# A change to a kernel

A Trainium2 kernel in raw Bass. Each change is traced through the code before it is run; then its result is given, and at the end why.

## The inputs

The reference program's inputs, by name, type and shape:

~~~text
L0_attn_x: float32 [4, 1024, 128]
L0_attn_Wq: float32 [128, 128]
L0_attn_bq: float32 [128]
L0_attn_Wk: float32 [128, 128]
L0_attn_bk: float32 [128]
L0_attn_Wv: float32 [128, 128]
L0_attn_bv: float32 [128]
L0_attn_Wo: float32 [128, 128]
L0_attn_bo: float32 [128]
L0_attn_layerscale: float32 [128]
L0_ffn_gate_w: float32 [8, 128]
L0_ffn_expert_bias: float32 [8]
L0_ffn_w_up: float32 [8, 512, 128]
L0_ffn_w_down: float32 [8, 128, 512]
~~~

## The kernel

This version passes the check below. Parts that the changes do not touch are left out, as marked.

~~~python
from contextlib import ExitStack
import numpy as np
import concourse.bass as bass
from concourse import mybir
F32 = mybir.dt.float32
F32R = mybir.dt.float32r
I32 = mybir.dt.int32
U32 = mybir.dt.uint32
ALU = mybir.AluOpType
ACT = mybir.ActivationFunctionType
AX = mybir.AxisListType
P = 128
LN_EPS = 1e-5
GATE_EPS = 1e-6
class Count:
    def __init__(self, sem):
        self.sem, self.n = sem, 0
    def up(self, ins):
        self.n += 1
        ins.then_inc(self.sem, 1)
    def settle(self, eng, ins):
        self.up(ins)
        eng.wait_ge(self.sem, self.n)
def build_program(nc, x, Wq, bq, Wk, bk, Wv, bv, Wo, bo, layerscale, gate_w, expert_bias, w_up, w_down, out):
    B, S, D = x.shape
    E, I, _ = w_up.shape
    assert D == P and S % 512 == 0 and I == 512
    BT = S // P
    NT = B * BT
    HALVES = 2
    HT = NT // HALVES
# ... lines 32 to 39 stand in the diff
    LOG_S = float(np.log(np.float32(S)))
    K_SCALE = float(1.0 / np.sqrt(np.float32(D)))
    xs = [nc.dram_tensor(f"sorted_x{h}", [FT * P, D], F32, kind="Internal").ap() for h in range(HALVES)]
    ys = [nc.dram_tensor(f"sorted_y{h}", [FT * P, D], F32, kind="Internal").ap() for h in range(HALVES)]
    x_t = x.rearrange("b (t p) d -> p (b t) d", p=P)
    out_t = out.rearrange("b (t p) d -> p (b t) d", p=P)
    with ExitStack() as ctx:
        def sb(name, shape, dt=F32):
            return ctx.enter_context(nc.sbuf_tensor(name, shape, dt))
        def sem(name):
            return ctx.enter_context(nc.semaphore(name))
        X = sb("X", [P, NT, D])
        XN2 = sb("XN2", [P, NT, D])
        wup_hi = sb("wup_hi", [P, E * I], F32R)
        wup_lo = sb("wup_lo", [P, E * I], F32R)
        wdn = sb("wdn", [P, E * IC * 2 * D], F32R)
# ... lines 56 to 59 left out
        w_o = sb("w_o", [P, P])
        b_row = sb("b_row", [P, 6, P])
# ... lines 62 to 65 left out
        ident = sb("ident", [P, P])
        ones = sb("ones", [P, P])
        before = sb("before", [P, P])
        zeros = sb("zeros", [P, 2, D])
        neg_log_s = sb("neg_log_s", [P, 1])
        xn = sb("xn", [P, BT, D])
# ... lines 72 to 76 left out
        QK = sb("QK", [P, BT, 2, P])
        V = sb("V", [P, 2, BT, D])
        probs = sb("probs", [P, 2, S])
# ... lines 80 to 86 stand in the diff
        mv_n = sb("mv_n", [P, BT, 2])
        ss_qk = sb("ss_qk", [P, 2, BT])
        ss_p = sb("ss_p", [P, BT])
        r_x = sb("r_x", [P, BT])
# ... lines 91 to 96 stand in the diff
        thr = sb("thr", [P, HT])
        tix = sb("tix", [P, FT])
        m1 = sb("m1", [P, HT])
# ... lines 100 to 114 left out
        exf = sb("exf", [P, FT])
        exp_packed = sb("exp_packed", [P, FT])
        experts = sb("experts", [P, HALVES, FT], I32)
# ... lines 118 to 140 stand in the diff
        up_loaded = [sem(f"up_loaded{i}") for i in range(2)]
        dn_loaded = [sem(f"dn_loaded{i}") for i in range(2)]
        cleared = sem("cleared")
# ... lines 144 to 147 left out
        act_drained = sem("act_drained")
        dve_drained = sem("dve_drained")
        scores_done = sem("scores_done")
        probs_ready = sem("probs_ready")
        pv_done = sem("pv_done")
        oT_ready = sem("oT_ready")
# ... lines 154 to 164 left out
        xn2_ready = sem("xn2_ready")
        exp_in = sem("exp_in")
        exp_out = sem("exp_out")
# ... lines 168 to 174 stand in the diff
        up_done = sem("up_done")
        hid_ready = sem("hid_ready")
        hT_done = sem("hT_done")
        hhi_ready = sem("hhi_ready")
# ... lines 179 to 203 stand in the diff
        NJ = B * BT
        for J in range(NJ):
            b, j = divmod(J, BT)
# ... lines 207 to 212 left out
            if b > HB and (b - 1) % HB == 0 and j == 1:
                plan.append(("step", J, ("rt", (b - 1) // HB - 1, 0)))
# ... lines 215 to 223 stand in the diff
        number = {s: n for n, s in enumerate(steps)}
        act_at, dve_at, na, nd = {}, {}, 0, 0
# ... lines 226 to 235 left out
        def _(sp):
# ... lines 237 to 243 left out
            for b in range(1, B):
                sp.dma_start(X[:, b * BT:(b + 1) * BT, :], x_t[:, b * BT:(b + 1) * BT, :]).then_inc(x_loaded[b], 16)
            sp.wait_ge(consts, 4)
            for h in range(HALVES):
                sp.dma_start(xs[h].rearrange("(p r) d -> p r d", p=P), zeros[:, 0:1, :].to_broadcast([P, FT, D])).then_inc(cleared, 16)
            for e in range(E):
                if e >= 2:
# ... lines 251 to 281 stand in the diff
        def _(pool):
            own = Count(s_pool)
# ... lines 284 to 297 left out
            def rsqrt(dst, src, scale, n):
                own.settle(pool, pool.tensor_scalar(nv[:, 0:n], src, scale, LN_EPS, ALU.mult, ALU.add))
                own.settle(pool, pool.tensor_scalar(dst.bitcast(I32), nv[:, 0:n].bitcast(I32), -0.5, float(0x5f3759df), ALU.mult, ALU.add))
                own.settle(pool, pool.tensor_scalar(nh[:, 0:n], nv[:, 0:n], -0.5, None, ALU.mult))
                for _ in range(3):
                    own.settle(pool, pool.tensor_tensor(ntm[:, 0:n], dst, nh[:, 0:n], ALU.mult))
                    own.settle(pool, pool.tensor_tensor(ntm[:, 0:n], dst, ntm[:, 0:n], ALU.mult))
                    own.settle(pool, pool.tensor_scalar(ntm[:, 0:n], ntm[:, 0:n], 1.5, None, ALU.add))
                    own.settle(pool, pool.tensor_tensor(dst, dst, ntm[:, 0:n], ALU.mult))
# ... lines 307 to 322 left out
            def scatter(h, t_from, t_to):
                if t_from == 0:
                    if h == 0:
                        pool.wait_ge(cleared, 16 * HALVES)
                    pool.wait_ge(xn2_ready, (h + 1) * HB)
                    pool.wait_ge(routed, h + 1)
                for t in range(t_from, t_to):
                    for k in range(TOPK):
                        pool.indirect_dma_start(xs[h][:, :], bass.IndirectOffsetOnAxis(ap=slots[:, h, k, t:t + 1], axis=0),
                                                XN2[:, h * HT + t, :], None).then_inc(scattered[h], 16)
# ... lines 333 to 343 stand in the diff
                                                bass.IndirectOffsetOnAxis(ap=slots[:, h, k, g * BT % HT + t:g * BT % HT + t + 1], axis=0)
                                                ).then_inc(gathered[g], 16)
# ... lines 346 to 348 left out
            for b in range(B):
# ... lines 350 to 359 left out
                if b == B - 1:
                    scatter(0, 3, HT)
# ... lines 362 to 369 stand in the diff
            def act_step(s):
                kind, b, g = s
                W = bank(s)
# ... lines 373 to 386 left out
                elif kind == "wd":
                    act.activation(wdn_parts(b)[:, :, 0, :], W.rearrange("p (c h) -> p c h", h=D), ACT.Copy).then_inc(act_drained, 1)
# ... lines 389 to 391 left out
            def scale_q(b):
                act.wait_ge(rk_ready, b + 1)
# ... lines 394 to 399 stand in the diff
                if what == "scores":
                    b, j = divmod(J, BT)
                    if J == 0:
                        act.wait_ge(consts, 4)
                    act.wait_ge(scores_done, J + 1)
                    if J >= 2:
                        act.wait_ge(pv_done, J - 1)
                    act.activation(probs[:, J % 2, :], psS[:, J % 2, :], ACT.Sigmoid, bias=neg_log_s[:, 0:1],
                                   scale=K_SCALE).then_inc(probs_ready, 1)
                elif what == "pv":
                    if J % BT == BT - 1:
                        act.wait_ge(pv_done, J + 1)
# ... lines 412 to 458 stand in the diff
            def split3(dst, lhs, rhs, start=True, stop=True):
                pe.matmul(dst, lhs[0], rhs[0], start=True, stop=False)
                pe.matmul(dst, lhs[0], rhs[1], start=False, stop=False)
                return pe.matmul(dst, lhs[1], rhs[0], start=False, stop=True)
            def pe_step(s):
                kind, b, g = s
                W = bank(s)
                if number[s] >= 2:
                    last = steps[number[s] - 2]
# ... lines 468 to 535 left out
            def pv(J):
                b, j = divmod(J, BT)
                pe.wait_ge(probs_ready, J + 1)
                if j == 0 and b > 0:
                    pe.wait_ge(oT_ready, b)
                for g in range(QG):
# ... lines 542 to 613 stand in the diff
            def stats(dst_mv, src, base_t):
                for t in range(BT):
                    ins = dve.bn_stats(bst[:, t, :], src[:, base_t + t, :])
                own.settle(dve, ins)
                for t in range(BT):
                    ins = dve.bn_aggr(dst_mv[:, t, :], bst[:, t, :])
                return ins
# ... lines 621 to 641 left out
            def centre(dst, src, i, width=P):
                own.settle(dve, dve.tensor_reduce(wsum[:, i:i + 1], src, AX.X, ALU.add))
                own.settle(dve, dve.tensor_scalar(wsum[:, i:i + 1], wsum[:, i:i + 1], -1.0 / P, None, ALU.mult))
                ins = dve.tensor_scalar(dst, src, wsum[:, i:i + 1], None, ALU.add)
                return ins
            def dve_step(s):
                kind, b, g = s
                W = bank(s)
# ... lines 650 to 652 left out
                if "A" in READERS[kind]:
                    dve.wait_ge(act_drained, act_at[s])
                cols = slice(g * 512, (g + 1) * 512)
                if kind == "wa":
                    dve.wait_ge(row_loaded, 16 * 6)
# ... lines 658 to 667 stand in the diff
                    own.settle(dve, centre(b_row[:, 1, :], b_row[:, 1, :], 5))
                    dve.engine_nop().then_inc(weights_ready, 1)
                    return
                if kind == "gt":
                    dve.tensor_copy(gate_T[:, :], W[:, 0:E]).then_inc(dve_drained, 1)
                elif kind == "qkv":
                    if g == 0 and b > 0:
                        dve.wait_ge(step_done, number[("kT", b - 1, 1)] + 1)
                        dve.wait_ge(rk_ready, b)
                        if b >= 2:
                            dve.wait_ge(pv_done, BT * (b - 1))
                    dve.tensor_tensor(QK[:, g, :, :], W[:, 0:2 * P].rearrange("p (a d) -> p a d", a=2), b_row[:, 0:2, :], ALU.add)
# ... lines 680 to 688 stand in the diff
                                      ).then_inc(dve_drained, 1)
                elif kind == "kT":
                    dve.tensor_tensor(kT_lo[:, b % 2, cols], W, kT_hi[:, b % 2, cols].bitcast(F32), ALU.subtract
                                      ).then_inc(dve_drained, 1)
                elif kind == "wd":
                    dve.tensor_tensor(wdn_parts(b)[:, :, 1, :], W.rearrange("p (c h) -> p c h", h=D), wdn_parts(b)[:, :, 0, :].bitcast(F32),
                                      ALU.subtract).then_inc(dve_drained, 1)
                elif kind == "wu":
                    e = slice(b * I, (b + 1) * I)
                    dve.tensor_tensor(wup_lo[:, e], W, wup_hi[:, e].bitcast(F32), ALU.subtract).then_inc(dve_drained, 1)
                elif kind == "pj":
                    bias = b_row[:, 3:4, :].to_broadcast([P, GT, D])
                    ins = dve.tensor_tensor(proj[:, g * GT:(g + 1) * GT, :], W.rearrange("p (t d) -> p t d", d=D), bias, ALU.add)
# ... lines 702 to 710 stand in the diff
                    ins = dve.tensor_tensor(L[:, b * BT:(b + 1) * BT, :], W[:, 0:BT * E].rearrange("p (t e) -> p t e", e=E), bias, ALU.add)
                    ins.then_inc(dve_drained, 1)
                    dve.wait_ge(dve_drained, dve_at[s])
# ... lines 714 to 716 left out
            def residual(b):
                dve.wait_ge(rp_ready, b + 1)
                for t in range(BT):
                    T = b * BT + t
                    ins = dve.scalar_tensor_tensor(out=X[:, T, :], in0=proj[:, t, :], scalar=r_p[:, t:t + 1], in1=X[:, T, :],
# ... lines 722 to 753 left out
            def route_slots(h, W):
# ... lines 755 to 767 left out
                own.settle(dve, dve.tensor_tensor(ext[:, :, :], endt[:, :].unsqueeze(1).to_broadcast([P, FT, E]),
                                                  tix[:, :].unsqueeze(2).to_broadcast([P, FT, E]), ALU.is_le))
# ... lines 770 to 777 stand in the diff
                own.settle(dve, dve.tensor_tensor(ra[:, :, :], ra[:, :, :], incl[:, :, :].rearrange("p e t -> p t e"), ALU.add))
                own.settle(dve, dve.tensor_tensor(ra[:, :, :], ra[:, :, :], over_t(base[:, :]), ALU.add))
                for k in range(TOPK):
                    own.settle(dve, dve.tensor_tensor(rb[:, :, :], ra[:, :, :], oh[k][:, :, :], ALU.mult))
# ... lines 782 to 787 stand in the diff
                if s is not None and s[0] == "nT" and s[2] == 0:
                    norm_n(s[1])
# ... lines 790 to 800 left out
                        residual(s[1])
                if what == "scores" and J % BT == 3 and J // BT + 2 < B:
# ... lines 803 to 879 stand in the diff
    import numpy as _np
    import concourse.bacc as _bacc
# ... lines 882 to 885 left out
    for name in _INS:
        a = _np.ascontiguousarray(inputs[name])
        arrays[f"in_{name}_dram"] = a
        args.append(nc.dram_tensor(f"in_{name}_dram", a.shape, _mybir.dt.from_np(a.dtype), kind="ExternalInput").ap())
    shape = inputs['L0_attn_x'].shape
    args.append(nc.dram_tensor("out_0_dram", shape, _mybir.dt.float32, kind="ExternalOutput").ap())
# ... lines 892 to 894 left out
~~~

## The check

Each version is built for the chip and then run in the instruction-level simulator with its race detector on. The run must end, and the outputs must be finite and agree with the reference within bounds. A version can fail by a data race, a semaphore race, a deadlock, NaN or inf, wrong values, a read of memory that it has not written, or a refusal by the build. The simulator fills memory that was never written with NaN and refuses most reads of bytes that still belong to an earlier tile. The race detector takes semaphore waits and drains, with what follows from them, as order. Queue order serves between TensorE's matmuls and transposes, except in the row-tile case below; on another engine it does not order a compute instruction's write after an earlier compute instruction's read, whatever the distance. It also counts as data races, when nothing orders them, two engines on one PSUM bank and 32-partition quadrant, reads included; two matmuls from different row tiles of one tiling mode into one bank and quadrant; and two Pool instructions in which different Q7 cores both read or both write the same 16 partitions, the cores being counted from each operand's start partition. A wait on an engine's compute instruction covers its earlier compute instructions. Most reads of SBUF or PSUM bytes last written under another tensor's name are refused, padding included.

## Change 1, to the kernel above

~~~diff
--- before.py
+++ after.py
@@ -32,8 +32,12 @@
     HB = B // HALVES
     TOPK = 2
     FT = (HT * P * TOPK + E * (P - 1)) // P
-    LOOPS = (FT - 4) // 2
-    AHEAD = 6
+    STEPS = FT + 3
+    PEEL = (13, 5)
+    UNROLL = 4
+    FINAL_FROM = 17
+    LOOPS = [(FT - 6 - PEEL[0]) // UNROLL, (FINAL_FROM - PEEL[1]) // UNROLL]
+    PACK = UNROLL + 3
     IC = I // P
     QG = S // 512
     GT = 512 // P
@@ -80,7 +84,7 @@
         oT = sb("oT", [P, S])
         proj = sb("proj", [P, BT, D])
         xn2T = xnT
-        scrap = sb("scrap", [P, P])
+        scrap = sb("scrap", [P, GT, P])
         L = sb("L", [P, NT, E])
         bst = sb("bst", [P, BT, 6])
         mv_x = sb("mv_x", [P, BT, 2])
@@ -91,6 +95,8 @@
         r_qk = sb("r_qk", [P, 2, BT])
         r_p = sb("r_p", [P, BT])
         r_n = sb("r_n", [P, BT])
+        mv_f = sb("mv_f", [P, BT, 2])
+        r_f = sb("r_f", [P, 2, BT])
         nv, nh, ntm = (sb(n, [P, 2 * BT]) for n in ("newton_v", "newton_h", "newton_t"))
         desc = sb("desc", [P, E])
         seg = sb("seg", [P, E * HT])
@@ -118,23 +124,23 @@
         gates = sb("gates", [P, HALVES, TOPK, HT])
         slots_f = sb("slots_f", [P, HT])
         slots = sb("slots", [P, HALVES, TOPK, HT], U32)
-        xin = sb("xin", [P, 2, D])
+        xin = sb("xin", [P, 4, D])
         xT_hi = sb("xT_hi", [P, 2, P], F32R)
         xT_lo = sb("xT_lo", [P, 2, P], F32R)
         hid = probs[:, 0, :].rearrange("p (a i) -> p a i", a=2)
         hT_hi = kT_hi[:, 0, :].rearrange("p (a i) -> p a i", a=2)
         hT_lo = kT_lo[:, 0, :].rearrange("p (a i) -> p a i", a=2)
-        yo = sb("yo", [P, 2, D])
+        yo = sb("yo", [P, 4, D])
         G = [QK, V[:, :, :, :].rearrange("p a t d -> p (a t d)").rearrange("p (t k d) -> p t k d", k=TOPK, d=D)]
         fo = proj
-        fz = oT[:, :].rearrange("p (t d) -> p t d", d=D)
+        fz = [oT[:, :].rearrange("p (t d) -> p t d", d=D), xn[:, :, :]]
         psS = ctx.enter_context(nc.psum_tensor("psS", [P, 2, S], F32))
         psO = ctx.enter_context(nc.psum_tensor("psO", [P, S], F32))
         psW = ctx.enter_context(nc.psum_tensor("psW", [P, 2, 512], F32))
         psU = psS[:, 0, :].rearrange("p (a n) -> p a n", a=2)
         psH = psS[:, 1, :].rearrange("p (a n) -> p a n", a=2)
-        psX = psO[:, :].rearrange("p (a n) -> p a n", a=2)
-        psY = psW
+        psX = psO[:, 0:P]
+        psY = psO[:, 512:512 + 2 * D]
         x_loaded = [sem(f"x_loaded{b}") for b in range(B)]
         w_loaded = sem("w_loaded")
         row_loaded = sem("row_loaded")
@@ -168,7 +174,7 @@
         chosen_ready = sem("chosen_ready")
         routed = sem("routed")
         scattered = [sem(f"scattered{h}") for h in range(HALVES)]
-        xin_loaded = [sem(f"xin_loaded{i}") for i in range(2)]
+        xin_loaded = [sem(f"xin_loaded{i}") for i in range(4)]
         xT_done = sem("xT_done")
         xhi_ready = sem("xhi_ready")
         xlo_ready = sem("xlo_ready")
@@ -179,25 +185,27 @@
         hlo_ready = sem("hlo_ready")
         down_done = sem("down_done")
         yo_ready = sem("yo_ready")
-        y_stored = [sem(f"y_stored{i}") for i in range(2)]
+        y_stored = [sem(f"y_stored{i}") for i in range(4)]
         gathered = [sem(f"gathered{g}") for g in range(NT // BT)]
         mixed0 = sem("mixed0")
-        f_in = sem("f_in")
-        f_norm = sem("f_norm")
-        g_free = sem("g_free")
+        mixed = sem("mixed")
+        f_stats = sem("f_stats")
+        rf_ready = sem("rf_ready")
+        f_scaled = sem("f_scaled")
+        f_added = sem("f_added")
         final_ready = sem("final_ready")
         stored = [sem(f"stored{g}") for g in range(NT // BT)]
         s_dve, s_act, s_pool = sem("dve_own"), sem("act_own"), sem("pool_own")
         def front(b):
-            return {0: [("xT", b, 0), ("xT", b, 1)],
-                    1: [("qkv", b, 0), ("qkv", b, 1)], 2: [("qkv", b, 2), ("qkv", b, 3)],
-                    3: [("qkv", b, 4), ("qkv", b, 5)], 4: [("qkv", b, 6), ("qkv", b, 7)],
-                    6: [("qT", b, 0), ("kT", b, 0)], 7: [("qT", b, 1), ("kT", b, 1)]}
+            return {0: [("xT", b, 0), ("xT", b, 1)], 1: [("qkv", b, t) for t in range(0, 3)],
+                    2: [("qkv", b, t) for t in range(3, 6)], 3: [("qkv", b, t) for t in range(6, BT)],
+                    5: [("qT", b, 0), ("kT", b, 0)], 6: [("qT", b, 1), ("kT", b, 1)]}
         def back(b):
-            return {2: [("pj", b, 0), ("pj", b, 1)], 5: [("nT", b, 0), ("nT", b, 1)], 6: [("lg", b, 0)]}
+            return {1: [("pj", b, 0)], 2: [("pj", b, 1)], 5: [("nT", b, 0)], 6: [("nT", b, 1)], 7: [("lg", b, 0)]}
         def weights_of(J):
-            e, odd = J // 4, J % 4
-            return [("wu", e, 0)] if odd == 1 else [("wd", e, 0)] if odd == 3 else []
+            b, j = divmod(J, BT)
+            n = {0: 0, 3: 1, 4: 2, 7: 3}.get(j)
+            return [] if n is None else [("wu" if n % 2 == 0 else "wd", 2 * b + n // 2, 0)]
         plan = [("setup", -1, s) for s in (("wa", 0, 0), ("gt", 0, 0))]
         for s in range(8):
             plan += [("step", -1, st) for st in front(0).get(s, [])]
@@ -215,9 +223,20 @@
             if J > 0:
                 plan.append(("pv", J - 1, None))
         plan.append(("pv", NJ - 1, None))
-        for s in range(8):
-            plan += [("step", NJ, st) for st in back(B - 1).get(s, [])]
-        plan.append(("step", NJ, ("rt", HALVES - 1, 0)))
+        beside = {1: [("pj", B - 1, 0)], 2: [("pj", B - 1, 1)], 8: [("nT", B - 1, 0)], 9: [("nT", B - 1, 1)],
+                  10: [("lg", B - 1, 0)], 12: [("rt", HALVES - 1, 0)]}
+        for i in range(PEEL[0]):
+            plan.append(("expert", i, None))
+            plan += [("step", NJ, st) for st in beside.get(i, [])]
+        def pieces(g):
+            return {0: ("mix", g, 0), 1: ("mix", g, 1), 2: ("stat", g, 0), 3: ("stat", g, 1), 5: ("norm", g, 0), 6: ("norm", g, 1),
+                    7: ("stat2", g, 0), 8: ("stat2", g, 1), 10: ("norm2", g, 0), 11: ("norm2", g, 1)}
+        GROUPS = NT // BT
+        final_beside = {}
+        for g in range(GROUPS // 2):
+            for n, piece in pieces(g).items():
+                final_beside.setdefault(FINAL_FROM + 12 * g + n, []).append(piece)
+        final_after = [piece for g in range(GROUPS // 2, GROUPS) for piece in pieces(g).values()]
         READERS = {"wa": "V", "gt": "V", "xT": "A", "qkv": "V", "qT": "AV", "kT": "AV", "pj": "V",
                    "nT": "A", "lg": "V", "wu": "AV", "wd": "AV", "rt": "V"}
         steps = [s for _, _, s in plan if s is not None]
@@ -251,31 +270,40 @@
                     sp.wait_ge(step_done, number[("wd", e - 2, 0)] + 1)
                 sp.dma_start(stage_up[:, e % 2, :, :], w_up[e].rearrange("(c p) h -> p c h", p=P)).then_inc(up_loaded[e % 2], 16)
                 sp.dma_start(stage_dn[:, e % 2, :], w_down[e]).then_inc(dn_loaded[e % 2], 16)
+            def store_final(g):
+                sp.wait_ge(final_ready, g + 1)
+                sp.dma_start(out_t[:, g * BT:(g + 1) * BT, :], fz[g % 2]).then_inc(stored[g], 16)
             for h in range(HALVES):
                 t0 = h * FT
                 sp.wait_ge(scattered[h], 16 * HT * TOPK)
-                for i in range(AHEAD):
-                    if t0 + i >= 2:
-                        sp.wait_ge(xT_done, t0 + i - 1)
-                    sp.dma_start(xin[:, (t0 + i) % 2, :], xs[h][i * P:(i + 1) * P, :]).then_inc(xin_loaded[(t0 + i) % 2], 16)
-                PAIRS = (FT - AHEAD) // 2
-                with sp.Fori(0, PAIRS) as k:
-                    for u in range(2):
-                        sp.wait_ge(yo_ready, k * 2 + (t0 + u + 1))
-                        sp.dma_start(ys[h][bass.ds(k * (2 * P) + u * P, P), :], yo[:, (t0 + u) % 2, :]).then_inc(y_stored[(t0 + u) % 2], 16)
-                        sp.wait_ge(xT_done, k * 2 + (t0 + u + AHEAD - 1))
-                        sp.dma_start(xin[:, (t0 + u + AHEAD) % 2, :], xs[h][bass.ds(k * (2 * P) + (u + AHEAD) * P, P), :]
-                                     ).then_inc(xin_loaded[(t0 + u + AHEAD) % 2], 16)
-                for i in range(2 * PAIRS, FT):
-                    sp.wait_ge(yo_ready, t0 + i + 1)
-                    sp.dma_start(ys[h][i * P:(i + 1) * P, :], yo[:, (t0 + i) % 2, :]).then_inc(y_stored[(t0 + i) % 2], 16)
-                    if i + AHEAD < FT:
-                        sp.wait_ge(xT_done, t0 + i + AHEAD - 1)
-                        sp.dma_start(xin[:, (t0 + i + AHEAD) % 2, :], xs[h][(i + AHEAD) * P:(i + AHEAD + 1) * P, :]
-                                     ).then_inc(xin_loaded[(t0 + i + AHEAD) % 2], 16)
-            for g in range(NT // BT):
-                sp.wait_ge(final_ready, g + 1)
-                sp.dma_start(out_t[:, g * BT:(g + 1) * BT, :], fz[:, :, :] if g % 2 == 0 else xn[:, :, :]).then_inc(stored[g], 16)
+                def load(i, k=0):
+                    t = t0 + i
+                    if i >= UNROLL or h > 0:
+                        sp.wait_ge(xT_done, UNROLL * k + t - UNROLL + 1)
+                    sp.dma_start(xin[:, t % 4, :], xs[h][bass.ds(UNROLL * P * k + i * P, P), :]).then_inc(xin_loaded[t % 4], 16)
+                def step(i, k=0):
+                    if i - 3 >= 0:
+                        sp.wait_ge(yo_ready, UNROLL * k + t0 + i - 2)
+                        sp.dma_start(ys[h][bass.ds(UNROLL * P * k + (i - 3) * P, P), :], yo[:, (t0 + i - 3) % 4, :]
+                                     ).then_inc(y_stored[(t0 + i - 3) % 4], 16)
+                    if i + 6 < FT:
+                        load(i + 6, k)
+                    if h == 1:
+                        for kind, g, half in final_beside.get(i - 2, []):
+                            if kind == "norm2" and half == 1:
+                                store_final(g)
+                for i in range(6):
+                    load(i)
+                for i in range(PEEL[h]):
+                    step(i)
+                with sp.Fori(0, LOOPS[h]) as k:
+                    for u in range(UNROLL):
+                        step(PEEL[h] + u, k)
+                for i in range(PEEL[h] + UNROLL * LOOPS[h], STEPS):
+                    step(i)
+            for g in range(GROUPS):
+                if FINAL_FROM + 12 * g + 11 + 2 >= STEPS or g >= GROUPS // 2:
+                    store_final(g)
             for g in range(NT // BT):
                 sp.wait_ge(stored[g], 16)
         @block.gpsimd
@@ -333,11 +361,10 @@
             def gather(g):
                 h = g * BT // HT
                 if g * BT % HT == 0:
-                    last = (h + 1) * FT
-                    pool.wait_ge(y_stored[0], 16 * ((last + 1) // 2))
-                    pool.wait_ge(y_stored[1], 16 * (last // 2))
+                    for r in range(4):
+                        pool.wait_ge(y_stored[r], 16 * len([t for t in range((h + 1) * FT) if t % 4 == r]))
                 if g >= 2:
-                    pool.wait_ge(g_free, g - 1)
+                    pool.wait_ge(mixed, 2 * (g - 1))
                 for t in range(BT):
                     for k in range(TOPK):
                         pool.indirect_dma_start(G[g % 2][:, t, k, :], None, ys[h][:, :],
@@ -362,8 +389,22 @@
             norm_p(B - 1)
             norm_n(B - 1)
             scatter(1, 0, HT)
-            for g in range(NT // BT):
-                gather(g)
+            def final_std(g, n):
+                pool.wait_ge(f_stats, 2 * g + n + 1)
+                rsqrt(r_f[:, 0, :], mv_f[:, :, 1], 1.0, BT)
+                own.settle(pool, pool.tensor_tensor(r_f[:, 1, :], mv_f[:, :, 0], r_f[:, 0, :], ALU.mult))
+                own.settle(pool, pool.tensor_scalar(r_f[:, 1, :], r_f[:, 1, :], -1.0, None, ALU.mult))
+                pool.engine_nop().then_inc(rf_ready, 1)
+            gather(0)
+            gather(1)
+            for g in range(GROUPS // 2):
+                final_std(g, 0)
+                final_std(g, 1)
+            gather(2)
+            gather(3)
+            for g in range(GROUPS // 2, GROUPS):
+                final_std(g, 0)
+                final_std(g, 1)
         @block.scalar
         def _(act):
             own = Count(s_act)
@@ -394,6 +435,42 @@
                 for t in range(BT):
                     ins = act.activation(QK[:, t, 0, :], QK[:, t, 0, :], ACT.Copy, scale=r_qk[:, 0, t:t + 1])
                 ins.then_inc(qs_ready, 1)
+            def expert_step(h, i, k=0):
+                t, k4 = h * FT + i, UNROLL * k
+                if 0 <= i < FT:
+                    act.wait_ge(up_done, k4 + t + 1)
+                    act.activation(hid[:, t % 2, :], psU[:, t % 2, :], ACT.Gelu).then_inc(hid_ready, 1)
+                if i + 2 < FT:
+                    act.wait_ge(xT_done, k4 + t + 3)
+                    act.activation(xT_hi[:, t % 2, :], psX, ACT.Copy).then_inc(xhi_ready, 1)
+                if 0 <= i - 1 < FT:
+                    act.wait_ge(hT_done, k4 + t)
+                    act.activation(hT_hi[:, (t - 1) % 2, :], psH[:, (t - 1) % 2, :], ACT.Copy).then_inc(hhi_ready, 1)
+            def first_tiles(h):
+                for i in range(-2, 0):
+                    expert_step(h, i)
+            def final_piece(kind, g, half):
+                h = g * BT // HT
+                tiles = range(half * BT // 2, (half + 1) * BT // 2)
+                if kind == "mix":
+                    if half == 0:
+                        act.wait_ge(gathered[g], 16 * BT * TOPK)
+                        if g > 0:
+                            act.wait_ge(f_scaled, 4 * (g - 1) + 2)
+                    for t in tiles:
+                        T = g * BT % HT + t
+                        ins = act.activation(fo[:, t, :], G[g % 2][:, t, 0, :], ACT.Copy, scale=gates[:, h, 0, T:T + 1])
+                    ins.then_inc(mixed0, 1)
+                elif kind in ("norm", "norm2"):
+                    n = int(kind == "norm2")
+                    if half == 0:
+                        act.wait_ge(rf_ready, 2 * g + n + 1)
+                        if n == 0 and g >= 2:
+                            act.wait_ge(stored[g - 2], 16)
+                    for t in tiles:
+                        src = fz[g % 2][:, t, :] if n else fo[:, t, :]
+                        ins = act.activation(fz[g % 2][:, t, :], src, ACT.Identity, bias=r_f[:, 1, t:t + 1], scale=r_f[:, 0, t:t + 1])
+                    ins.then_inc(f_scaled, 1)
             for what, J, s in plan:
                 if s is not None and s[0] == "qT" and s[2] == 0:
                     scale_q(s[1])
@@ -412,47 +489,28 @@
                         if J // BT > 0:
                             act.wait_ge(step_done, number[("pj", J // BT - 1, 1)] + 1)
                         act.activation(oT[:, :], psO[:, :], ACT.Copy).then_inc(oT_ready, 1)
+                elif what == "expert":
+                    if J == 0:
+                        first_tiles(0)
+                    expert_step(0, J)
                 elif s[0] == "rt":
                     route_exp(s[1])
                 else:
                     act_step(s)
-            def gelu(par, wait):
-                act.wait_ge(up_done, wait)
-                act.activation(hid[:, par, :], psU[:, par, :], ACT.Gelu).then_inc(hid_ready, 1)
-            def split_hi(par, wait):
-                act.wait_ge(xT_done, wait)
-                act.activation(xT_hi[:, par, :], psX[:, par, 0:P], ACT.Copy).then_inc(xhi_ready, 1)
-            def split_h(par, wait):
-                act.wait_ge(hT_done, wait)
-                act.activation(hT_hi[:, par, :], psH[:, par, :], ACT.Copy).then_inc(hhi_ready, 1)
             for h in range(HALVES):
-                t0 = h * FT
-                split_hi(t0 % 2, t0 + 1)
-                split_hi((t0 + 1) % 2, t0 + 2)
-                gelu(t0 % 2, t0 + 1)
-                split_hi(t0 % 2, t0 + 3)
-                gelu((t0 + 1) % 2, t0 + 2)
-                split_hi((t0 + 1) % 2, t0 + 4)
-                split_h(t0 % 2, t0 + 1)
-                with act.Fori(0, LOOPS) as k:
-                    for u in range(2):
-                        gelu((t0 + u) % 2, k * 2 + (t0 + u + 3))
-                        split_hi((t0 + u) % 2, k * 2 + (t0 + u + 5))
-                        split_h((t0 + u + 1) % 2, k * 2 + (t0 + u + 2))
-                for i in range(2 + 2 * LOOPS, FT + 1):
-                    if i < FT:
-                        gelu((t0 + i) % 2, t0 + i + 1)
-                    if i + 2 < FT:
-                        split_hi((t0 + i) % 2, t0 + i + 3)
-                    split_h((t0 + i - 1) % 2, t0 + i)
-            for g in range(NT // BT):
-                h = g * BT // HT
-                act.wait_ge(gathered[g], 16 * BT * TOPK)
-                if g > 0:
-                    act.wait_ge(f_in, 2 * g - 1)
-                for t in range(BT):
-                    ins = act.activation(fo[:, t, :], G[g % 2][:, t, 0, :], ACT.Copy, scale=gates[:, h, 0, g * BT % HT + t:g * BT % HT + t + 1])
-                ins.then_inc(mixed0, 1)
+                if h > 0:
+                    first_tiles(h)
+                    for i in range(PEEL[h]):
+                        expert_step(h, i)
+                with act.Fori(0, LOOPS[h]) as k:
+                    for u in range(UNROLL):
+                        expert_step(h, PEEL[h] + u, k)
+                for i in range(PEEL[h] + UNROLL * LOOPS[h], STEPS):
+                    expert_step(h, i)
+                    for piece in final_beside.get(i, []) if h == 1 else []:
+                        final_piece(*piece)
+            for piece in final_after:
+                final_piece(*piece)
         @block.tensor
         def _(pe):
             pe.wait_ge(consts, 5)
@@ -542,72 +600,83 @@
                     cols = slice(g * 512, (g + 1) * 512)
                     ins = pe.matmul(psO[:, cols], V[:, b % 2, j, :], probs[:, J % 2, cols], start=(j == 0), stop=(j == BT - 1))
                 ins.then_inc(pv_done, 1)
+            def turn_x(t, k, loads):
+                pe.wait_ge(xin_loaded[t % 4], 16 * k + loads)
+                if t > 0:
+                    pe.wait_ge(xlo_ready, UNROLL * k + t)
+                pe.transpose(psX, xin[:, t % 4, :], ident[:, :]).then_inc(xT_done, 1)
+            def up(t, k, off):
+                pe.wait_ge(xlo_ready, UNROLL * k + t + 1)
+                dst, w = psU[:, t % 2, :], bass.ds(off, I)
+                pe.matmul(dst, xT_hi[:, t % 2, :], wup_hi[:, w], start=True, stop=False)
+                pe.matmul(dst, xT_hi[:, t % 2, :], wup_lo[:, w], start=False, stop=False)
+                pe.matmul(dst, xT_lo[:, t % 2, :], wup_hi[:, w], start=False, stop=True).then_inc(up_done, 1)
+            def turn_h(t, k):
+                pe.wait_ge(hid_ready, UNROLL * k + t + 1)
+                for c in range(IC):
+                    ins = pe.transpose(psH[:, t % 2, c * P:(c + 1) * P], hid[:, t % 2, c * P:(c + 1) * P], ident[:, :])
+                ins.then_inc(hT_done, 1)
+            def down(t, k, off):
+                pe.wait_ge(hlo_ready, UNROLL * k + t + 1)
+                if t > 0:
+                    pe.wait_ge(yo_ready, UNROLL * k + t)
+                for c in range(IC):
+                    w = wdn[:, bass.ds(off * 2 + c * 2 * D, 2 * D)]
+                    pe.matmul(psY, hT_hi[:, t % 2, c * P:(c + 1) * P], w, start=(c == 0), stop=False)
+                    ins = pe.matmul(psY, hT_lo[:, t % 2, c * P:(c + 1) * P], w, start=False, stop=(c == IC - 1))
+                ins.then_inc(down_done, 1)
+            def expert_step(h, i, k, offs):
+                t = h * FT + i
+                if 0 <= i < FT:
+                    up(t, k, offs[1])
+                if i + 2 < FT:
+                    turn_x(t + 2, k, 16 * ((t + 2) // 4 + 1))
+                if 0 <= i - 3:
+                    down(t - 3, k, offs[0])
+                if 0 <= i - 1 < FT:
+                    turn_h(t - 1, k)
+            def offsets(h, i, n):
+                packed = pe.value_load(experts[0:1, h, bass.ds(i, 1)], min_val=0, max_val=E ** PACK - 1)
+                return [pe.snap(((packed >> (3 * u)) & (E - 1)) * I) for u in range(n)]
+            def peeled(h, i, known={}):
+                first = i - i % UNROLL
+                at = min(max(first - 3, 0), FT - 1)
+                if known.get("at") != (h, at):
+                    known["at"], known["offs"] = (h, at), offsets(h, at, min(PACK, FT - at))
+                o = known["offs"]
+                expert_step(h, i, 0, (o[i - 3 - at] if i >= 3 else None, o[i - at] if 0 <= i < FT else None))
+            def first_tiles(h):
+                pe.wait_ge(routed, h + 1)
+                if h == 0:
+                    pe.wait_ge(oT_ready, B)
+                    pe.wait_ge(probs_ready, NJ)
+                    pe.wait_ge(act_drained, act_at[("wd", E - 1, 0)])
+                    pe.wait_ge(dve_drained, dve_at[("wd", E - 1, 0)])
+                for i in range(-2, 0):
+                    expert_step(h, i, 0, None)
             for what, J, s in plan:
                 if what == "scores":
                     scores(J)
                 elif what == "pv":
                     pv(J)
+                elif what == "expert":
+                    if J == 0:
+                        first_tiles(0)
+                    peeled(0, J)
                 else:
                     pe_step(s)
-            def turn_x(par, xin_wait):
-                pe.wait_ge(xin_loaded[par], xin_wait)
-                pe.transpose(psX[:, par, 0:P], xin[:, par, :], ident[:, :]).then_inc(xT_done, 1)
-            def up(par, t1, off):
-                pe.wait_ge(xlo_ready, t1)
-                dst = psU[:, par, :]
-                pe.matmul(dst, xT_hi[:, par, :], wup_hi[:, bass.ds(off, I)], start=True, stop=False)
-                pe.matmul(dst, xT_hi[:, par, :], wup_lo[:, bass.ds(off, I)], start=False, stop=False)
-                pe.matmul(dst, xT_lo[:, par, :], wup_hi[:, bass.ds(off, I)], start=False, stop=True).then_inc(up_done, 1)
-            def turn_h(par, t1):
-                pe.wait_ge(hid_ready, t1)
-                for c in range(IC):
-                    ins = pe.transpose(psH[:, par, c * P:(c + 1) * P], hid[:, par, c * P:(c + 1) * P], ident[:, :])
-                ins.then_inc(hT_done, 1)
-            def down(par, t1, off):
-                pe.wait_ge(hlo_ready, t1)
-                for c in range(IC):
-                    w = wdn[:, bass.ds(off * 2 + c * 2 * D, 2 * D)]
-                    pe.matmul(psY[:, par, 0:2 * D], hT_hi[:, par, c * P:(c + 1) * P], w, start=(c == 0), stop=False)
-                    ins = pe.matmul(psY[:, par, 0:2 * D], hT_lo[:, par, c * P:(c + 1) * P], w, start=False, stop=(c == IC - 1))
-                ins.then_inc(down_done, 1)
             for h in range(HALVES):
-                t0 = h * FT
-                def offsets(i, n):
-                    packed = pe.value_load(experts[0:1, h, bass.ds(i, 1)], min_val=0, max_val=16 ** 4 - 1)
-                    return [pe.snap(((packed >> (4 * u)) & (E - 1)) * I) for u in range(n)]
-                pe.wait_ge(routed, h + 1)
-                if h == 0:
-                    pe.wait_ge(act_drained, act_at[steps[-1]])
-                    pe.wait_ge(dve_drained, dve_at[steps[-1]])
-                    pe.wait_ge(oT_ready, B)
-                    pe.wait_ge(probs_ready, NJ)
-                def fill(i):
-                    return 16 * ((t0 + i) // 2 + 1)
-                offs = offsets(0, 2)
-                turn_x(t0 % 2, fill(0))
-                turn_x((t0 + 1) % 2, fill(1))
-                up(t0 % 2, t0 + 1, offs[0])
-                turn_x(t0 % 2, fill(2))
-                up((t0 + 1) % 2, t0 + 2, offs[1])
-                turn_x((t0 + 1) % 2, fill(3))
-                turn_h(t0 % 2, t0 + 1)
-                with pe.Fori(0, LOOPS) as k:
-                    offs = offsets(k * 2, 4)
-                    for u in range(2):
-                        up((t0 + u) % 2, k * 2 + (t0 + u + 3), offs[u + 2])
-                        turn_x((t0 + u) % 2, k * 16 + fill(u + 4))
-                        down((t0 + u) % 2, k * 2 + (t0 + u + 1), offs[u])
-                        turn_h((t0 + u + 1) % 2, k * 2 + (t0 + u + 2))
-                last = 2 * LOOPS
-                offs = offsets(last, 4) + (offsets(FT - 1, 1) if FT - last > 4 else [])
-                for i in range(2 + last, FT + 2):
-                    if i < FT:
-                        up((t0 + i) % 2, t0 + i + 1, offs[i - last])
-                    if i + 2 < FT:
-                        turn_x((t0 + i) % 2, fill(i + 2))
-                    down((t0 + i - 2) % 2, t0 + i - 1, offs[i - 2 - last])
-                    if i - 1 < FT:
-                        turn_h((t0 + i - 1) % 2, t0 + i)
+                if h > 0:
+                    first_tiles(h)
+                    for i in range(PEEL[h]):
+                        peeled(h, i)
+                n = PEEL[h]
+                with pe.Fori(0, LOOPS[h]) as k:
+                    offs = offsets(h, k * UNROLL + (n - 3), PACK)
+                    for u in range(UNROLL):
+                        expert_step(h, n + u, k, (offs[u], offs[u + 3]))
+                for i in range(n + UNROLL * LOOPS[h], STEPS):
+                    peeled(h, i)
         @block.vector
         def _(dve):
             own = Count(s_dve)
@@ -658,10 +727,10 @@
                     own.settle(dve, centre(w_qkv[:, 0:P], W[:, 0:P], 0))
                     own.settle(dve, centre(w_qkv[:, P:2 * P], W[:, P:2 * P], 1))
                     own.settle(dve, dve.tensor_copy(w_qkv[:, 2 * P:3 * P], W[:, 2 * P:3 * P]))
-                    ins = dve.tensor_tensor(scrap[:, :], W[:, 3 * P:4 * P], b_row[:, 4, :], ALU.mult)
+                    ins = dve.tensor_tensor(scrap[:, 0, :], W[:, 3 * P:4 * P], b_row[:, 4, :], ALU.mult)
                     ins.then_inc(dve_drained, 1)
                     dve.wait_ge(dve_drained, dve_at[s])
-                    own.settle(dve, centre(w_o[:, :], scrap[:, :], 2))
+                    own.settle(dve, centre(w_o[:, :], scrap[:, 0, :], 2))
                     own.settle(dve, centre(b_row[:, 0, :], b_row[:, 0, :], 3))
                     own.settle(dve, dve.tensor_tensor(b_row[:, 3, :], b_row[:, 3, :], b_row[:, 4, :], ALU.mult))
                     own.settle(dve, centre(b_row[:, 3, :], b_row[:, 3, :], 4))
@@ -680,9 +749,11 @@
                     dve.tensor_tensor(V[:, b % 2, g, :], W[:, 2 * P:3 * P], b_row[:, 2, :], ALU.add).then_inc(dve_drained, 1)
                     dve.wait_ge(dve_drained, dve_at[s])
                     for a in range(2):
-                        own.settle(dve, dve.tensor_tensor_reduce(out=scrap[:, :], in0=QK[:, g, a, :], in1=QK[:, g, a, :], scale=1.0, scalar=0.0,
-                                                                 op0=ALU.mult, op1=ALU.add, accum_out=ss_qk[:, a, g:g + 1]))
+                        ins = dve.tensor_tensor_reduce(out=scrap[:, a, :], in0=QK[:, g, a, :], in1=QK[:, g, a, :], scale=1.0, scalar=0.0,
+                                                       op0=ALU.mult, op1=ALU.add, accum_out=ss_qk[:, a, g:g + 1])
+                    own.up(ins)
                     if g == BT - 1:
+                        dve.wait_ge(own.sem, own.n)
                         dve.engine_nop().then_inc(qk_stats, 1)
                 elif kind == "qT":
                     dve.tensor_tensor(qT_lo[:, b % 2, cols], W, qT_hi[:, b % 2, cols].bitcast(F32), ALU.subtract
@@ -702,9 +773,10 @@
                     ins.then_inc(dve_drained, 1)
                     dve.wait_ge(dve_drained, dve_at[s])
                     for t in range(g * GT, (g + 1) * GT):
-                        own.settle(dve, dve.tensor_tensor_reduce(out=scrap[:, :], in0=proj[:, t, :], in1=proj[:, t, :], scale=1.0, scalar=0.0,
+                        own.up(dve.tensor_tensor_reduce(out=scrap[:, t % GT, :], in0=proj[:, t, :], in1=proj[:, t, :], scale=1.0, scalar=0.0,
                                                        op0=ALU.mult, op1=ALU.add, accum_out=ss_p[:, t:t + 1]))
                     if g == QG - 1:
+                        dve.wait_ge(own.sem, own.n)
                         dve.engine_nop().then_inc(p_stats, 1)
                 elif kind == "lg":
                     bias = eb_row[:, :].unsqueeze(1).to_broadcast([P, BT, E])
@@ -770,8 +842,8 @@
                 own.settle(dve, dve.tensor_reduce(exf[:, :], ext[:, :, :], AX.X, ALU.add))
                 own.settle(dve, dve.tensor_scalar(exf[:, :], exf[:, :], float(E - 1), None, ALU.min))
                 own.settle(dve, dve.tensor_copy(exp_packed[:, :], exf[:, :]))
-                for u in range(1, 4):
-                    own.settle(dve, dve.scalar_tensor_tensor(out=exp_packed[:, 0:FT - u], in0=exf[:, u:FT], scalar=float(16 ** u),
+                for u in range(1, PACK):
+                    own.settle(dve, dve.scalar_tensor_tensor(out=exp_packed[:, 0:FT - u], in0=exf[:, u:FT], scalar=float(E ** u),
                                                              in1=exp_packed[:, 0:FT - u], op0=ALU.mult, op1=ALU.add))
                 own.settle(dve, dve.tensor_copy(experts[:, h, :], exp_packed[:, :]))
                 own.settle(dve, dve.tensor_tensor(incl[:, :, :], incl[:, :, :], tot[:, :, :], ALU.subtract))
@@ -782,6 +854,58 @@
                     own.settle(dve, dve.tensor_reduce(slots_f[:, :], rb[:, :, :], AX.X, ALU.add))
                     own.settle(dve, dve.tensor_copy(slots[:, h, k, :], slots_f[:, :]))
                 dve.engine_nop().then_inc(routed, 1)
+            def expert_step(h, i, k=0):
+                t, k4 = h * FT + i, UNROLL * k
+                if i + 2 < FT:
+                    dve.wait_ge(xhi_ready, k4 + t + 3)
+                    dve.tensor_tensor(xT_lo[:, t % 2, :], psX, xT_hi[:, t % 2, :].bitcast(F32), ALU.subtract).then_inc(xlo_ready, 1)
+                if 0 <= i - 3:
+                    dve.wait_ge(down_done, k4 + t - 2)
+                    if t - 3 >= 4:
+                        dve.wait_ge(y_stored[(t - 3) % 4], 16 * k + 16 * ((t - 3) // 4))
+                    dve.tensor_reduce(yo[:, (t - 3) % 4, :], psY.rearrange("p (a d) -> p d a", a=2), AX.X, ALU.add).then_inc(yo_ready, 1)
+                if 0 <= i - 1 < FT:
+                    par = (t - 1) % 2
+                    dve.wait_ge(hhi_ready, k4 + t)
+                    dve.tensor_tensor(hT_lo[:, par, :], psH[:, par, :], hT_hi[:, par, :].bitcast(F32), ALU.subtract).then_inc(hlo_ready, 1)
+            def first_tiles(h):
+                for i in range(-2, 0):
+                    expert_step(h, i)
+            def final_piece(kind, g, half):
+                h = g * BT // HT
+                T0 = g * BT
+                tiles = range(half * BT // 2, (half + 1) * BT // 2)
+                half_tiles = slice(half * BT // 2, (half + 1) * BT // 2)
+                fin = fz[g % 2]
+                if kind == "mix":
+                    dve.wait_ge(mixed0, 2 * g + half + 1)
+                    for t in tiles:
+                        T = T0 % HT + t
+                        ins = dve.scalar_tensor_tensor(out=fo[:, t, :], in0=G[g % 2][:, t, 1, :], scalar=gates[:, h, 1, T:T + 1],
+                                                       in1=fo[:, t, :], op0=ALU.mult, op1=ALU.add)
+                    ins.then_inc(mixed, 1)
+                elif kind in ("stat", "stat2"):
+                    n = int(kind == "stat2")
+                    src = fin if n else fo
+                    if n:
+                        dve.wait_ge(f_scaled, 4 * g + half + 1)
+                        dve.tensor_tensor(fin[:, half_tiles, :], fin[:, half_tiles, :], XN2[:, T0 + tiles[0]:T0 + tiles[-1] + 1, :],
+                                          ALU.add).then_inc(f_added, 1)
+                        dve.wait_ge(f_added, 2 * g + half + 1)
+                    else:
+                        dve.wait_ge(mixed, 2 * g + half + 1)
+                    for t in tiles:
+                        ins = dve.bn_stats(bst[:, t, :], src[:, t, :])
+                    own.settle(dve, ins)
+                    for t in tiles:
+                        ins = dve.bn_aggr(mv_f[:, t, :], bst[:, t, :])
+                    own.up(ins)
+                    if half == 1:
+                        dve.wait_ge(own.sem, own.n)
+                        dve.engine_nop().then_inc(f_stats, 1)
+                elif kind == "norm2" and half == 1:
+                    dve.wait_ge(f_scaled, 4 * g + 4)
+                    dve.tensor_tensor(fin, fin, X[:, T0:T0 + BT, :], ALU.add).then_inc(final_ready, 1)
             stats_x(0)
             norm_x(0)
             for what, J, s in plan:
@@ -803,77 +927,24 @@
                     stats_x(J // BT + 2)
                 if what == "scores" and J % BT == 7 and J // BT + 2 < B:
                     norm_x(J // BT + 2)
-            def split_lo(par, wait):
-                dve.wait_ge(xhi_ready, wait)
-                dve.tensor_tensor(xT_lo[:, par, :], psX[:, par, 0:P], xT_hi[:, par, :].bitcast(F32), ALU.subtract
-                                  ).then_inc(xlo_ready, 1)
-            def split_h(par, wait):
-                dve.wait_ge(hhi_ready, wait)
-                dve.tensor_tensor(hT_lo[:, par, :], psH[:, par, :], hT_hi[:, par, :].bitcast(F32), ALU.subtract
-                                  ).then_inc(hlo_ready, 1)
-            def take_y(par, wait, stored_before):
-                dve.wait_ge(down_done, wait)
-                if stored_before is not None:
-                    dve.wait_ge(y_stored[par], stored_before)
-                dve.tensor_reduce(yo[:, par, :], psY[:, par, 0:2 * D].rearrange("p (a d) -> p d a", a=2), AX.X, ALU.add
-                                  ).then_inc(yo_ready, 1)
+                if what == "expert":
+                    if J == 0:
+                        first_tiles(0)
+                    expert_step(0, J)
             for h in range(HALVES):
-                t0 = h * FT
-                split_lo(t0 % 2, t0 + 1)
-                split_lo((t0 + 1) % 2, t0 + 2)
-                split_lo(t0 % 2, t0 + 3)
-                split_lo((t0 + 1) % 2, t0 + 4)
-                split_h(t0 % 2, t0 + 1)
-                first = 2 if h == 0 else 0
-                for i in range(2, 2 + first):
-                    split_lo((t0 + i) % 2, t0 + i + 3)
-                    take_y((t0 + i) % 2, t0 + i - 1, None)
-                    split_h((t0 + i - 1) % 2, t0 + i)
-                with dve.Fori(first // 2, LOOPS) as k:
-                    for u in range(2):
-                        split_lo((t0 + u) % 2, k * 2 + (t0 + u + 5))
-                        take_y((t0 + u) % 2, k * 2 + (t0 + u + 1), k * 16 + 16 * ((t0 + u) // 2))
-                        split_h((t0 + u + 1) % 2, k * 2 + (t0 + u + 2))
-                for i in range(2 + 2 * LOOPS, FT + 2):
-                    if i + 2 < FT:
-                        split_lo((t0 + i) % 2, t0 + i + 3)
-                    take_y((t0 + i) % 2, t0 + i - 1, 16 * ((t0 + i - 2) // 2))
-                    if i - 1 < FT:
-                        split_h((t0 + i - 1) % 2, t0 + i)
-            def rsqrt(dst, src, n):
-                own.settle(dve, dve.tensor_scalar(nv[:, 0:n], src, 1.0, LN_EPS, ALU.mult, ALU.add))
-                own.up(dve.tensor_scalar(dst.bitcast(I32), nv[:, 0:n].bitcast(I32), -0.5, float(0x5f3759df), ALU.mult, ALU.add))
-                own.settle(dve, dve.tensor_scalar(nh[:, 0:n], nv[:, 0:n], -0.5, None, ALU.mult))
-                for _ in range(3):
-                    own.settle(dve, dve.tensor_tensor(ntm[:, 0:n], dst, nh[:, 0:n], ALU.mult))
-                    own.settle(dve, dve.tensor_tensor(ntm[:, 0:n], dst, ntm[:, 0:n], ALU.mult))
-                    own.settle(dve, dve.scalar_tensor_tensor(out=dst, in0=ntm[:, 0:n], scalar=1.5, in1=dst, op0=ALU.add, op1=ALU.mult))
-            for g in range(NT // BT):
-                h = g * BT // HT
-                T0 = g * BT
-                fin = fz if g % 2 == 0 else xn
-                dve.wait_ge(mixed0, g + 1)
-                for t in range(BT):
-                    ins = dve.scalar_tensor_tensor(out=fo[:, t, :], in0=G[g % 2][:, t, 1, :], scalar=gates[:, h, 1, T0 % HT + t:T0 % HT + t + 1],
-                                                   in1=fo[:, t, :], op0=ALU.mult, op1=ALU.add)
-                ins.then_inc(g_free, 1)
-                dve.wait_ge(g_free, g + 1)
-                own.settle(dve, stats(mv_n, fo, 0))
-                rsqrt(r_n[:, :], mv_n[:, :, 1], BT)
-                if g >= 2:
-                    dve.wait_ge(stored[g - 2], 16)
-                for t in range(BT):
-                    ins = dve.tensor_scalar(fin[:, t, :], fo[:, t, :], mv_n[:, t, 0:1], r_n[:, t:t + 1], ALU.subtract, ALU.mult)
-                ins.then_inc(f_in, 1)
-                dve.wait_ge(f_in, 2 * g + 1)
-                own.settle(dve, dve.tensor_tensor(fin[:, :, :], fin[:, :, :], XN2[:, T0:T0 + BT, :], ALU.add))
-                own.settle(dve, stats(mv_n, fin, 0))
-                rsqrt(r_n[:, :], mv_n[:, :, 1], BT)
-                for t in range(BT):
-                    ins = dve.tensor_scalar(fin[:, t, :], fin[:, t, :], mv_n[:, t, 0:1], r_n[:, t:t + 1], ALU.subtract, ALU.mult)
-                ins.then_inc(f_in, 1)
-                dve.wait_ge(f_in, 2 * g + 2)
-                dve.tensor_tensor(fin[:, :, :], fin[:, :, :], X[:, T0:T0 + BT, :], ALU.add).then_inc(final_ready, 1)
+                if h > 0:
+                    first_tiles(h)
+                    for i in range(PEEL[h]):
+                        expert_step(h, i)
+                with dve.Fori(0, LOOPS[h]) as k:
+                    for u in range(UNROLL):
+                        expert_step(h, PEEL[h] + u, k)
+                for i in range(PEEL[h] + UNROLL * LOOPS[h], STEPS):
+                    expert_step(h, i)
+                    for piece in final_beside.get(i, []) if h == 1 else []:
+                        final_piece(*piece)
+            for piece in final_after:
+                final_piece(*piece)
 _INS = ['L0_attn_x', 'L0_attn_Wq', 'L0_attn_bq', 'L0_attn_Wk', 'L0_attn_bk', 'L0_attn_Wv', 'L0_attn_bv', 'L0_attn_Wo',
         'L0_attn_bo', 'L0_attn_layerscale', 'L0_ffn_gate_w', 'L0_ffn_expert_bias', 'L0_ffn_w_up', 'L0_ffn_w_down']
 def kernel(**inputs):
~~~

### Trace

1. Hunks in order.
- Constants: `STEPS`, `PEEL`, `UNROLL`, per-half `LOOPS`, `PACK`.
- Buffers: `scrap` holds 4 rows; `mv_f` and `r_f` are new; `xin` and `yo` get 4 slots; `fz` becomes a pair (`oT`, `xn`); `psX` and `psY` move to `psO` columns 0:128 and 512:768.
- Semaphores: four `xin_loaded`, four `y_stored`; `mixed`, `f_stats`, `rf_ready`, `f_scaled`, `f_added` replace `f_in`, `f_norm`, `g_free`.
- Plan: front, back and weight steps move; 13 expert steps run beside the last back steps; final pieces run beside half 1.
- SP, Pool, ACT, PE, DVE: the expert pipeline is rewritten; Pool computes the final rsqrt; `scrap` settles are reduced; packing goes from 4x4 bits to 7x3 bits.

2. Sizes. PSUM of 4096 floats per partition gives 3S + 1024, so S = 1024 fits exactly and BT = 8. The 3-bit fields, with `2 * b + n // 2` covering all experts, agree with E = 8 and B = 4. Then NT = 32, HT = 16, FT = 5112 // 128 = 39, STEPS = 42, LOOPS = [20 // 4, 12 // 4] = [5, 3]. Half 0 loops over 13..32, tail 33..41; half 1 loops over 5..16, tail 17..41.

3. Banks. `psU` is banks 0-1, `psH` 2-3, `psX` 4, `psY` 5, `psW` 6-7. Can the peeled experts collide with `pj`, `nT`, `lg`, `rt`? Those use `psW`, which the experts no longer touch. The earlier users of banks 0-5 are closed by `oT_ready, B` and `probs_ready, NJ` in PE's `first_tiles`.

4. `psX` has one buffer. ACT reads tile t, then DVE after `xhi_ready`; PE overwrites with t+1 only after `xlo_ready, UNROLL * k + t` in tile numbering. The DVE read follows the ACT read, so both are over. `psY` is the same through `yo_ready` before `down`.

5. Double buffers at tile t, step i.
- `up(t)` rewrites `psU[t%2]`; Gelu(t-2) is covered by `hid_ready` = t-1, waited by `turn_h(t-2)` in the previous step.
- `turn_h(t-1)` rewrites `psH`; `down(t-3)` just before waited `hlo_ready` t-2, so ACT and DVE have both read tile t-3.
- `xT_hi` for t+2 follows `up_done` t+1; `xT_lo` follows through `xhi_ready`.
- `hid` for t follows `hT_done` t-1 from ACT's previous step.
- `hT_hi` for t-1 follows `hT_done` t, an increment later in PE's queue than `down(t-3)`; a wait covers earlier instructions.

Half boundary: tile 39 into `xT_hi[1]` needs `up(37)`; ACT waited `up_done` 38 at step 37. Tile 39's `turn_h` has no `down` beside it, but `down(37)` came at half 0's step 40. Neither boundary leaves an unordered access.

6. Does the ring of waits turn? PE step i needs DVE's `xlo_ready` t+2 (step i-1), `hlo_ready` t-2 (i-2), `yo_ready` t-3 (i-1) and ACT's `hid_ready` t (i-1). ACT step i needs PE step i; DVE step i needs ACT and PE step i. Every dependence inside a step runs PE to ACT to DVE, and none returns. First trip: `turn_x(0)` needs only `xin_loaded[0]` = 16.

7. SP. Load t waits `xT_done` >= t-3, so tile t-4 was transposed out of slot t%4. Six initial loads: tile 4 waits 1, tile 5 waits 2, both from PE's steps -2 and -1. Last loop trip of half 0: i = 16, k = 4 loads row block 38, in bounds. Store t-3 uses slot (t-3)%4; DVE waits `16 * ((t - 3) // 4)`, the number of earlier uses. Tile 39: slot 3, 144, nine uses (3..35). Two stores on one semaphore are never in flight together, which the Trainium skill's DMA page warns about, because the rewrite of `yo` waits for the earlier store and SP waits for that rewrite.

8. Offsets. i = 4..7: at = 1, indices 0..3 and 3..6. i = 36..38: at = 33, six fields, index 5 at 38. i = 40, 41: at = 37, two fields, 0 and 1. Loop half 0: base 10, `offs[u]` is tile 10+u = i-3, `offs[u + 3]` is 13+u. The packed maximum is 8^7 - 1 = 2097151, below 2^24, so the fp32 packing on VectorE is exact (the Trainium skill, VectorE page).

9. `known` survives the hardware loop: does a stale register set match afterwards? Half 0 leaves at = 9, the next is i = 33 with at = 29; half 1 leaves 1, next 13. Both reload.

10. Weights: `weights_of` gives n = 0..3 per b, experts 2b and 2b+1, ending with `wd` 7 at j = 7. PE waits on `act_at` and `dve_at` of that step before the first `up`.

11. Reduced settles. The two qkv reductions write `scrap` rows 0 and 1. The next step's writes follow `dve.wait_ge(dve_drained, dve_at[s])`, attached to a later DVE instruction, which covers them. `pj` writes rows 0..3 after the same kind of wait. Both statistics signals follow a wait on `own.n`. So no write pair lacks a wait.

12. Plan moves. qkv ends at j = 3, `nT` runs at 5 and 6, `lg` at 7, the next `xT` at 0: the shared `xnT` keeps its order. `pv_done, BT * (b - 1)` still precedes qkv at j = 1. `lg` of b = 1 at b = 2, j = 7 precedes `rt` half 0 at b = 3, j = 1. The stated waits of `act_step` and Pool's norm order are left out; the event order p, x, qk is unchanged by the printed lines.

13. Peel versus Pool: PE's expert 0 needs `scattered[0]`, issued in Pool's b = B-1 iteration before `norm_p(B - 1)`, and not dependent on `pj` of b = 3. `rt` for half 1 follows i = 12; half 1 is first needed after step 41.

14. Gathers. `gather(0)` waits 160, 160, 160, 144. Can half 1's stores complete those counts early? Tile 40 goes to slot 0 only after DVE waited 160 there. `gather(2)` waits `mixed` 2, both halves of group 0, and DVE's mix followed ACT's `mixed0`.

15. Final pieces. `f_scaled` rises by four per group: stat2 waits 4g+1 and 4g+2, the last add 4g+4. `mv_f` is rewritten by stat2 only after ACT's norm, hence after `rf_ready`. Pool rewrites `r_f` for n = 1 after `f_stats` 2g+2, which DVE gave after `f_scaled` 4g+2, so ACT's reads are over. For the next group DVE waited 4g+4 before `f_stats`. `fo` is rewritten after `f_scaled` 4(g-1)+2, and DVE's stats preceded that through `rf_ready`. `bst` halves are disjoint, with a wait at half 1. `f_added` orders the in-place add before `bn_stats`. `fz` reuse waits `stored[g - 2]`; for groups 0 and 1 the last readers of `oT` and `xn` lie before expert work.

16. Values: ACT's `Identity` with scale r and bias -mean·r equals the former subtract and multiply; Pool's `rsqrt` uses the same eps and three iterations. The operands are SBUF only for Pool. Pieces occupy steps 17..28 and 29..40, within 42. SP stores group 0 at step 30; group 1 has 42 >= STEPS, so it is stored after the loop, once. Neither store waits on something behind it.

17. Space grows by about 3.7 KiB per partition; the total cannot be formed from the printed lines.

18. Weighing: no printed line gives a fault. The riskiest new access is PE's reuse of the single `psX` bank against two readers, closed by `pe.wait_ge(xlo_ready, UNROLL * k + t)`. Residual risk lies in unseen waits that the moved steps rely on and in register or space limits. The forecast is that the check would be passed.

Verdict before the run: it passes the check (chance of passing: 79 in 100).

### Result

The version passed the check.

## Why change 1 passed

A near version deadlocked:

~~~text
DeadlockException: Deadlock detected!
simulate(): machine quiescent with 41 timeline(s) still parked — deadlock:
  core 0 I-1656: parked on SemWait { wait: SyncWait { sync_type: semaphore, id: 163, ant_name: Some("f_stats"), wait_mode: sem_ge_imm, wait_value: Some(8), wait_reg: None }, receive_overhead_ns: 35 }
  core 0 I-2401: parked on SemWait { wait: SyncWait { sync_type: semaphore, id: 169, ant_name: Some("stored1"), wait_mode: sem_ge_imm, wait_value: Some(16), wait_reg: None }, receive_overhead_ns: 8 }
[cut]
~~~

From that version to this one:

~~~diff
--- before.py
+++ after.py
@@ -302,6 +302,7 @@
                 for i in range(PEEL[h] + UNROLL * LOOPS[h], STEPS):
                     step(i)
-            for g in range(GROUPS // 2, GROUPS):
-                store_final(g)
+            for g in range(GROUPS):
+                if FINAL_FROM + 12 * g + 11 + 2 >= STEPS or g >= GROUPS // 2:
+                    store_final(g)
             for g in range(NT // BT):
                 sp.wait_ge(stored[g], 16)
~~~

The place most easily broken is the final store of group 1. Inside SP's `step`, a store comes two steps after `norm2` half 1. Group 0 ends at piece step 17 + 11 = 28, so it is stored at i = 30. Group 1 ends at 17 + 12 + 11 = 40 and would need i = 42, but STEPS = 42 ends the steps at 41. The line `if FINAL_FROM + 12 * g + 11 + 2 >= STEPS or g >= GROUPS // 2:` gives 42 >= 42 for g = 1, so group 1 is stored after the steps. For g = 0 it gives 30, so that group is not stored twice.

The near version's loop took only groups 2 and 3, so nothing incremented `stored[1]`. ACT's `act.wait_ge(stored[g - 2], 16)` at group 3 is likely I-2401, parked on `stored1` at 16. DVE's `stat2` of group 3 then cannot run, and Pool's `pool.wait_ge(f_stats, 2 * g + n + 1)` for g = 3, n = 1 asks for 8, the value at which I-1656 is parked.

The deciding rule comes from the code: every waited count needs an increment that is actually issued.

The trace in hindsight. The forecast was right. Step 16 decided it: it put group 1's pieces at 29..40 and found "group 1 has 42 >= STEPS, so it is stored after the loop, once". Step 15 cited the `stored[g - 2]` wait, though neither step followed what ACT, DVE and Pool would do if that store were missing. One clause of step 15 is false: the last reader of `oT` does not lie before expert work, because `beside` puts `pj` of the last b at expert steps 1 and 2 of half 0. This does no harm, since ACT first writes `fz[0]` at step 22 of half 1. Steps 12 and 13 rest partly on left-out lines of the plan, the norm order and Pool's last iteration. The pass settles, for the simulator, the space doubt of step 17 and the doubt over unseen waits in step 18; a chip run is not run.

To carry over. When work is issued from a software-pipelined loop at an offset from its producer, compute the last offset index against the loop's end, and check that each item is issued exactly once, inside or after it.
